# Reordering of the first-use weight preparation in the feed-forward block: scale row, low-rank product, transposes of u and projection ternary weights

A Trainium2 kernel in raw Bass, reviewed for correctness before it was run.

## The reference

~~~python
import numpy as np
import jax
import jax.numpy as jnp
def _softmax(x, axis=-1):
    return jax.nn.softmax(x, axis=axis)
def _gelu(x):
    return jax.nn.gelu(x, approximate=True)
def _silu(x):
    return jax.nn.silu(x)
def _sigmoid(x):
    return jax.nn.sigmoid(x)
def _layernorm(x, axis=-1, eps=1e-05):
    m = jnp.mean(x, axis=axis, keepdims=True)
    v = jnp.var(x, axis=axis, keepdims=True)
    return (x - m) / jnp.sqrt(v + eps)
def _scatter_add(tgt, idx, src, axis=0):
    return tgt.at[idx].add(src)
def _segment_sum(src, seg, n):
    return jax.ops.segment_sum(src, seg, n)
kernel_name = 'mk_hybrid_d1_jaxref_r4_88188e'
def setup_inputs(seed: int=0):
    np.random.seed(seed)
    _w = jnp.asarray
    def _L0_attn_a_setup():
        import jax, jax.numpy as jnp
        import numpy as np
        EPS = 1e-05
        key = jax.random.key(seed)
        ks = jax.random.split(key, 16)
        B, T, D = (8, 512, 256)
        Hh, KD, VD, LR, GLR = (4, 128, 256, 32, 64)
        s = 0.02
        w = lambda k, shape: jax.random.normal(k, shape, jnp.float32) * s
        return {'hidden_states': jax.random.normal(ks[0], (B, T, D), jnp.float32), 'mu_x': w(ks[1], (D,)), 'W_x1': w(ks[2], (5 * LR, D)), 'W_x2': w(ks[3], (D, 5 * LR)), 'x_bias': jnp.zeros((5, D), jnp.float32), 'W_r': w(ks[4], (KD, D)), 'W_k': w(ks[5], (KD, D)), 'W_v': w(ks[6], (VD, D)), 'W_g': w(ks[7], (VD, D)), 'A_w': w(ks[8], (GLR, D)), 'B_w': w(ks[9], (KD, GLR)), 'b_w': jnp.zeros((KD,), jnp.float32), 'bonus': w(ks[10], (Hh, KD // Hh)), 'gn_weight': jnp.ones((VD,), jnp.float32), 'gn_bias': jnp.zeros((VD,), jnp.float32), 'W_o': w(ks[11], (D, VD))}
    _L0_attn_a_in = _L0_attn_a_setup()
    def _L0_attn_b_setup():
        import jax, jax.numpy as jnp
        import numpy as np
        import math
        def _alibi_slopes(n_heads):
            def pow2(n):
                start = 2 ** (-2 ** (-(math.log2(n) - 3)))
                return [start ** i for i in range(n)]
            if math.log2(n_heads).is_integer():
                slopes = pow2(n_heads)
            else:
                closest = 2 ** math.floor(math.log2(n_heads))
                slopes = pow2(closest) + _alibi_slopes(2 * closest).tolist()[0::2][:n_heads - closest]
            return np.asarray(slopes, dtype=np.float32)
        key = jax.random.key(seed)
        ks = jax.random.split(key, 4)
        B, L, D = (2, 512, 256)
        s = 1.0 / math.sqrt(D)
        return {'x': jax.random.normal(ks[0], (B, L, D), jnp.float32), 'Wqkv': jax.random.normal(ks[1], (D, 3 * D), jnp.float32) * s, 'bqkv': jnp.zeros((3 * D,), jnp.float32), 'Wout': jax.random.normal(ks[2], (D, D), jnp.float32) * s, 'bout': jnp.zeros((D,), jnp.float32)}
    _L0_attn_b_in = _L0_attn_b_setup()
    def _L0_ffn_setup():
        import jax, jax.numpy as jnp
        import numpy as np
        def _bitlinear(x, w_latent):
            scale = jax.lax.stop_gradient(jnp.clip(jnp.mean(jnp.abs(w_latent), axis=1, keepdims=True), 1e-05, None))
            tern = jnp.clip(jnp.round(w_latent / scale), -1.0, 1.0)
            w = w_latent + jax.lax.stop_gradient(tern - w_latent)
            return x @ (w * scale).T
        key = jax.random.key(seed)
        ks = jax.random.split(key, 6)
        dim, hidden, rank = (256, 1024, 16)
        B, S = (4, 1024)
        x = jax.random.normal(ks[0], (B, S, dim), dtype=jnp.float32)
        w_fc = 0.02 * jax.random.normal(ks[1], (hidden, dim), dtype=jnp.float32)
        w_proj = 0.02 * jax.random.normal(ks[2], (dim, hidden), dtype=jnp.float32)
        u = 0.02 * jax.random.normal(ks[3], (hidden, rank), dtype=jnp.float32)
        v = 0.02 * jax.random.normal(ks[4], (rank, dim), dtype=jnp.float32)
        fast_b = jax.random.normal(ks[5], (rank, rank), dtype=jnp.float32)
        gate = jnp.float32(0.05)
        return {'x': x, 'fast_b': fast_b, 'w_fc': w_fc, 'w_proj': w_proj, 'u': u, 'v': v, 'gate': gate}
    _L0_ffn_in = _L0_ffn_setup()
    _d = {'L0_attn_a_hidden_states': _L0_attn_a_in['hidden_states'], 'L0_attn_a_mu_x': _L0_attn_a_in['mu_x'], 'L0_attn_a_W_x1': _L0_attn_a_in['W_x1'], 'L0_attn_a_W_x2': _L0_attn_a_in['W_x2'], 'L0_attn_a_x_bias': _L0_attn_a_in['x_bias'], 'L0_attn_a_W_r': _L0_attn_a_in['W_r'], 'L0_attn_a_W_k': _L0_attn_a_in['W_k'], 'L0_attn_a_W_v': _L0_attn_a_in['W_v'], 'L0_attn_a_W_g': _L0_attn_a_in['W_g'], 'L0_attn_a_A_w': _L0_attn_a_in['A_w'], 'L0_attn_a_B_w': _L0_attn_a_in['B_w'], 'L0_attn_a_b_w': _L0_attn_a_in['b_w'], 'L0_attn_a_bonus': _L0_attn_a_in['bonus'], 'L0_attn_a_gn_weight': _L0_attn_a_in['gn_weight'], 'L0_attn_a_gn_bias': _L0_attn_a_in['gn_bias'], 'L0_attn_a_W_o': _L0_attn_a_in['W_o'], 'L0_attn_b_Wqkv': _L0_attn_b_in['Wqkv'], 'L0_attn_b_bqkv': _L0_attn_b_in['bqkv'], 'L0_attn_b_Wout': _L0_attn_b_in['Wout'], 'L0_attn_b_bout': _L0_attn_b_in['bout'], 'L0_ffn_fast_b': _L0_ffn_in['fast_b'], 'L0_ffn_w_fc': _L0_ffn_in['w_fc'], 'L0_ffn_w_proj': _L0_ffn_in['w_proj'], 'L0_ffn_u': _L0_ffn_in['u'], 'L0_ffn_v': _L0_ffn_in['v'], 'L0_ffn_gate': _L0_ffn_in['gate']}
    _x0 = _d['L0_attn_a_hidden_states']
    _d['L0_attn_a_hidden_states'] = jax.random.normal(jax.random.fold_in(jax.random.key(seed), 1), (8, 1024, 256), dtype=_x0.dtype)
    del _x0
    return _d
def reference(L0_attn_a_hidden_states, L0_attn_a_mu_x, L0_attn_a_W_x1, L0_attn_a_W_x2, L0_attn_a_x_bias, L0_attn_a_W_r, L0_attn_a_W_k, L0_attn_a_W_v, L0_attn_a_W_g, L0_attn_a_A_w, L0_attn_a_B_w, L0_attn_a_b_w, L0_attn_a_bonus, L0_attn_a_gn_weight, L0_attn_a_gn_bias, L0_attn_a_W_o, L0_attn_b_Wqkv, L0_attn_b_bqkv, L0_attn_b_Wout, L0_attn_b_bout, L0_ffn_fast_b, L0_ffn_w_fc, L0_ffn_w_proj, L0_ffn_u, L0_ffn_v, L0_ffn_gate):
    def _L0_attn_a_ref(hidden_states, mu_x, W_x1, W_x2, x_bias, W_r, W_k, W_v, W_g, A_w, B_w, b_w, bonus, gn_weight, gn_bias, W_o):
        import jax, jax.numpy as jnp
        import numpy as np
        EPS = 1e-05
        B, T, D = hidden_states.shape
        Hh = bonus.shape[0]
        x = hidden_states
        shifted = jnp.pad(x, ((0, 0), (1, 0), (0, 0)))[:, :T]
        delta = shifted - x
        lr = W_x1.shape[0] // 5
        z = jnp.tanh((x + delta * mu_x) @ W_x1.T).reshape(B, T, 5, lr)
        mus = jnp.einsum('blnr,dnr->blnd', z, W_x2.reshape(D, 5, lr)) + x_bias
        r_mu, w_mu, k_mu, v_mu, g_mu = (mus[:, :, i] for i in range(5))
        r = (x + delta * r_mu) @ W_r.T
        w = jnp.tanh((x + delta * w_mu) @ A_w.T) @ B_w.T + b_w
        k = (x + delta * k_mu) @ W_k.T
        v = (x + delta * v_mu) @ W_v.T
        g = (x + delta * g_mu) @ W_g.T
        K = W_r.shape[0] // Hh
        V = W_v.shape[0] // Hh
        r = r.reshape(B, T, Hh, K)
        k = k.reshape(B, T, Hh, K)
        w = -jnp.exp(w.reshape(B, T, Hh, K))
        v = v.reshape(B, T, Hh, V)
        u = bonus
        def step(S, inp):
            q_t, k_t, v_t, w_t = inp
            kv = k_t[..., :, None] * v_t[..., None, :]
            o_t = jnp.einsum('bhk,bhkv->bhv', q_t, S + u[None, :, :, None] * kv)
            S = jnp.exp(w_t)[..., None] * S + kv
            return (S, o_t)
        S0 = jnp.zeros((B, Hh, K, V), dtype=x.dtype)
        xs = (jnp.swapaxes(r, 0, 1), jnp.swapaxes(k, 0, 1), jnp.swapaxes(v, 0, 1), jnp.swapaxes(w, 0, 1))
        _, o = jax.lax.scan(step, S0, xs)
        o = jnp.swapaxes(o, 0, 1)
        mean = o.mean(-1, keepdims=True)
        var = o.var(-1, keepdims=True)
        o = (o - mean) / jnp.sqrt(var + EPS)
        o = o.reshape(B, T, Hh * V) * gn_weight + gn_bias
        o = o * jax.nn.silu(g)
        return o @ W_o.T
    def _L0_attn_b_ref(x, Wqkv, bqkv, Wout, bout):
        import jax, jax.numpy as jnp
        import numpy as np
        import math
        def _alibi_slopes(n_heads):
            def pow2(n):
                start = 2 ** (-2 ** (-(math.log2(n) - 3)))
                return [start ** i for i in range(n)]
            if math.log2(n_heads).is_integer():
                slopes = pow2(n_heads)
            else:
                closest = 2 ** math.floor(math.log2(n_heads))
                slopes = pow2(closest) + _alibi_slopes(2 * closest).tolist()[0::2][:n_heads - closest]
            return np.asarray(slopes, dtype=np.float32)
        n_heads = 16
        B, L, D = x.shape
        head_dim = D // n_heads
        qkv = (x @ Wqkv + bqkv).reshape(B, L, 3, n_heads, head_dim)
        q, k, v = (qkv[:, :, 0], qkv[:, :, 1], qkv[:, :, 2])
        scores = jnp.einsum('bqhd,bkhd->bhqk', q, k) / math.sqrt(head_dim)
        pos = jnp.arange(L)
        bias = -jnp.abs(pos[None, :] - pos[:, None]).astype(jnp.float32)
        slopes = jnp.asarray(_alibi_slopes(n_heads))
        scores = scores + slopes[None, :, None, None] * bias[None, None]
        probs = jax.nn.softmax(scores, axis=-1)
        out = jnp.einsum('bhqk,bkhd->bqhd', probs, v).reshape(B, L, D)
        return out @ Wout + bout
    def _L0_ffn_ref(x, fast_b, w_fc, w_proj, u, v, gate):
        import jax, jax.numpy as jnp
        import numpy as np
        def _bitlinear(x, w_latent):
            scale = jax.lax.stop_gradient(jnp.clip(jnp.mean(jnp.abs(w_latent), axis=1, keepdims=True), 1e-05, None))
            tern = jnp.clip(jnp.round(w_latent / scale), -1.0, 1.0)
            w = w_latent + jax.lax.stop_gradient(tern - w_latent)
            return x @ (w * scale).T
        h = _bitlinear(x, w_fc) + gate * (x @ v.T @ fast_b.T @ u.T)
        r = jnp.maximum(h, 0.0)
        return _bitlinear(r * r, w_proj)
    x = L0_attn_a_hidden_states
    x = x + _L0_attn_a_ref(_layernorm(x, axis=-1), L0_attn_a_mu_x, L0_attn_a_W_x1, L0_attn_a_W_x2, L0_attn_a_x_bias, L0_attn_a_W_r, L0_attn_a_W_k, L0_attn_a_W_v, L0_attn_a_W_g, L0_attn_a_A_w, L0_attn_a_B_w, L0_attn_a_b_w, L0_attn_a_bonus, L0_attn_a_gn_weight, L0_attn_a_gn_bias, L0_attn_a_W_o)
    x = x + _L0_ffn_ref(_layernorm(x, axis=-1), L0_ffn_fast_b, L0_ffn_w_fc, L0_ffn_w_proj, L0_ffn_u, L0_ffn_v, L0_ffn_gate)
    x = x + _L0_attn_b_ref(_layernorm(x, axis=-1), L0_attn_b_Wqkv, L0_attn_b_bqkv, L0_attn_b_Wout, L0_attn_b_bout)
    x = x + _L0_ffn_ref(_layernorm(x, axis=-1), L0_ffn_fast_b, L0_ffn_w_fc, L0_ffn_w_proj, L0_ffn_u, L0_ffn_v, L0_ffn_gate)
    return x
_drawn_inputs = setup_inputs
def setup_inputs(seed=0):
    import zlib
    import numpy as np
    out = dict(_drawn_inputs(seed))
    spreads = {'L0_attn_a_x_bias': (0.0, 0.379),
     'L0_attn_a_b_w': (0.0, 0.8),
     'L0_attn_a_gn_weight': (1.0, 0.6),
     'L0_attn_a_gn_bias': (0.0, 0.8),
     'L0_attn_b_bqkv': (0.0, 0.28),
     'L0_attn_b_bout': (0.0, 0.1)}
    factors = {'L0_attn_a_mu_x': 8.0,
     'L0_attn_a_W_x1': 7.776,
     'L0_attn_a_W_x2': 7.727,
     'L0_attn_a_A_w': 8.0,
     'L0_attn_a_B_w': 8.0,
     'L0_attn_a_bonus': 8.0,
     'L0_ffn_fast_b': 8.0,
     'L0_ffn_u': 8.0,
     'L0_ffn_v': 8.0}
    for name, (base, spread) in spreads.items():
        noise = np.random.default_rng([zlib.crc32(name.encode()), seed]).standard_normal(out[name].shape)
        drawn = base * np.exp(spread * noise) if base else spread * noise
        out[name] = jnp.asarray(drawn.astype(out[name].dtype))
    for name, factor in factors.items():
        out[name] = (out[name] * factor).astype(out[name].dtype)
    return out
~~~

## The kernel before

This version passed the check below.

Parts that the change does not touch are left out, as marked.

~~~python
import math
from contextlib import ExitStack
import numpy as np
from concourse import mybir
from concourse.bass import AP
F32 = mybir.dt.float32
BF16 = mybir.dt.bfloat16
F32R = mybir.dt.float32r
I32 = mybir.dt.int32
ALU = mybir.AluOpType
ACT = mybir.ActivationFunctionType
AX = mybir.AxisListType
P = 128
BATCH, SEQ, DIM = 8, 1024, 256
KT = DIM // P
TOKENS = BATCH * SEQ
BANK = 512
CHUNK = BANK
CT = CHUNK // P
CHUNKS = TOKENS // CHUNK
EPS = 1e-5
LOWEST = -3.0e38
HEADS_A, KD, VD, LOWRANK, GATERANK, MIXES = 4, 128, 256, 32, 64, 5
HK, HV = KD // HEADS_A, VD // HEADS_A
SUB = 32
BLOCK = 64
NEARBY = 6
LEVEL = [0] + [BLOCK + l * BLOCK // 2 for l in range(NEARBY)]
LEVELS_ADDED = NEARBY - 1
TREE = 7
HIDDEN, RANK = 1024, 16
HT = HIDDEN // P
HEADS, HD, GROUP = 16, 16, 4
GROUPS = HEADS // GROUP
QB = SEQ // P
HALVES = SEQ // BANK
MAIN = 3 * HD
BIASROWS = 2 * QB - 2
SHIFTROW = MAIN + BIASROWS
STACK = SHIFTROW + 2
ROWGROUPS = P // STACK
# ... lines 42 to 45 left out
def constants():
# ... lines 47 to 74 left out
    c["c_unit"] = np.tile(np.eye(STACK), (ROWGROUPS, 1))
# ... lines 76 to 105 left out
def recurrent_mixer(nc, banks, x_in, x_out, d):
    with nc.cleanup_on_exit(), ExitStack() as ctx:
        sb = lambda n, s, dt=F32: ctx.enter_context(nc.sbuf_tensor("a_" + n, s, dt))
        sem = lambda n: nc.alloc_semaphore("a_" + n)
        X_BUFS = 5
# ... lines 111 to 178 left out
        ORDER = (1, 0, 2, 3, 4)
        MIXED = ((0, 0), (1, 0), (0, 1), (1, 1), (2, 0), (3, 0), (2, 1), (3, 1), (4, 0), (4, 1))
        SCALED = [max(i for i, (j, _) in enumerate(MIXED) if j == mix) + 1 for mix in range(MIXES)]
        FIRSTS, WEIGHTS = 4, 6 + 1 + 6 + 4 + 2 * KT
        Z_ROWS = (P, 2 * LOWRANK)
        TURNS = range(-3, CHUNKS + 3)
# ... lines 185 to 197 left out
        def tensor(pe):
# ... lines 199 to 206 left out
            def low_rank(c, m):
# ... lines 208 to 211 left out
                pe.matmul(b[0:rows, :], w_x1[:, 0, m * P:m * P + rows], mixed_x[:, 0, :], start=True, stop=False)
                pe.matmul(b[0:rows, :], w_x1[:, 1, m * P:m * P + rows], mixed_x[:, 1, :], start=False, stop=True).then_inc(z_ready, 1)
            def mix_in(c, first):
                z = zs[c % 2]
                if c == 0 and first == 0:
                    pe.wait_ge(weights_in, 16 * WEIGHTS)
                    pe.wait_ge(readied, 1)
                pe.wait_ge(z_made, 2 * c + 2)
                for i in (first, first + 1):
# ... lines 221 to 226 left out
                    pe.matmul(b, w_x2[rows, n, kt * P:(kt + 1) * P], z[rows, n * LOWRANK // P, :],
                              start=True, stop=True, tile_position=(rows.start, 0)).then_inc(mu_ready, 1)
            def project(c, w, j, name, used_up, ready, rows=P):
                b, (used, n) = ring.take((name, c), used_up)
                pe.wait_ge(used, n)
                pe.wait_ge(*mixed(c, j))
                pe.matmul(b[0:rows, :], w[:, 0, :], mix(j)[:, 0, :], start=True, stop=False)
                pe.matmul(b[0:rows, :], w[:, 1, :], mix(j)[:, 1, :], start=False, stop=True).then_inc(ready, 1)
            def low(c):
                project(c, w_a, 0, "low", (low_made, c + 1), low_ready, GATERANK)
# ... lines 237 to 240 left out
            def decays(c):
                b, (used, n) = ring.take(("w", c), (decay_made, 2 * c + 1))
                pe.wait_ge(used, n)
                pe.wait_ge(low_made, c + 1)
                pe.matmul(b, w_b[:, :], gate_low[:, :], start=True, stop=True).then_inc(w_ready, 1)
            def values(c, h):
                b, (used, n) = ring.take(("v", c, h), (v_made, 2 * c + h + 1))
# ... lines 248 to 255 left out
            def gates(c, m):
# ... lines 257 to 259 left out
                pe.matmul(b, w_g[:, 0, m * P:(m + 1) * P], mix(4)[:, 0, :], start=True, stop=False)
                pe.matmul(b, w_g[:, 1, m * P:(m + 1) * P], mix(4)[:, 1, :], start=False, stop=True).then_inc(g_ready, 1)
            def pair_products(c, i):
                qs, ks = q_up[c % 2], k_up[c % 2]
# ... lines 264 to 270 left out
                for heads in ((0, 2), (1, 3)):
# ... lines 272 to 286 left out
                    if heads[0] == 0:
                        last.then_inc(half_multiplied, 1)
                        b, (used, n) = ring.take(("k", c, i), (k_tok_made, t + 1))
                        pe.wait_ge(used, n)
                        pe.transpose(b[:, 0:P], ks[TREE][:, tok:tok + P], ident[:, :]).then_inc(k_turned, 1)
                        pe.wait_ge(half_multiplied, t + 1)
                last.then_inc(multiplied, 1)
# ... lines 294 to 326 left out
            def project_out(c, i):
# ... lines 328 to 330 left out
                pe.matmul(b[:, 0:DIM], o_t[:, 0, i * P:(i + 1) * P], w_o[:, 0, :], start=True, stop=False)
                pe.matmul(b[:, 0:DIM], o_t[:, 1, i * P:(i + 1) * P], w_o[:, 1, :], start=False, stop=True).then_inc(y_ready, 1)
            pe.wait_ge(first_in, 16 * FIRSTS)
            pe.wait_ge(zeroed, 1)
# ... lines 335 to 369 left out
        def scalar(act):
# ... lines 371 to 374 left out
            def take_turned(c, kt):
# ... lines 376 to 379 left out
                if c >= 1:
                    act.wait_ge(carried, c)
                act.activation(xn_t[c % 2][:, kt, 1:], ring.at["xt", c, kt], ACT.Copy).then_inc(xt_made, 1)
            def take_low_rank(c, m):
                rows = Z_ROWS[m]
# ... lines 385 to 388 left out
            def low(c):
                if c == 0:
                    act.wait_ge(weights_in, 16 * WEIGHTS)
                    act.wait_ge(readied, 1)
                act.wait_ge(low_ready, c + 1)
# ... lines 394 to 403 left out
            def queries(c):
                act.wait_ge(r_ready, c + 1)
                used_up(c - 2)
                act.activation(q[c % 2][:, :], ring.at["r", c], ACT.Copy).then_inc(q_made, 1)
            def keys(c):
                act.wait_ge(k_ready, c + 1)
                used_up(c - 2)
                act.activation(k[c % 2][:, :], ring.at["k", c], ACT.Copy).then_inc(k_made, 1)
            def take_values(c, h):
                two = slice(2 * h, 2 * h + 2)
                act.wait_ge(v_ready, 2 * c + h + 1)
                used_up(c - 2)
                act.activation(v[c % 2][:, two, :], ring.at["v", c, h].rearrange("p (t n) -> p t n", t=2),
                               ACT.Copy).then_inc(v_made, 1)
            def take_gates(c, m):
                act.wait_ge(g_ready, 2 * c + m + 1)
# ... lines 420 to 422 left out
            def level(c, l):
# ... lines 424 to 433 left out
                act.activation(blocks(ks[l + 1][:, :])[:, :, 1, :], blocks(ks[l][:, :])[:, :, 1, :],
                               ACT.Copy).then_inc(tree_act, 1)
            def pair_products(c, i):
                t = CT * c + i
# ... lines 438 to 446 left out
                if t >= 2:
                    act.wait_ge(kv_ready, t - 1)
                act.activation(k_tok[t % 2][:, :], ring.at["k", c, i][:, 0:P], ACT.Copy).then_inc(k_tok_made, 1)
                for at in range(0, P, BLOCK):
                    rows = slice(at, at + BLOCK)
                    last = act.activation(weights[rows, :, rows], near[rows, :, :], ACT.Copy)
                last.then_inc(near_placed, 1)
            def output(c, i):
                act.wait_ge(o_ready, CT * c + i + 1)
                if c >= 2:
                    act.wait_ge(o_turned, 2 * (c - 1))
                act.activation(o_bufs[c % 2][:, i, :], ring.at["o", c, i][:, 0:VD], ACT.Copy).then_inc(o_made, 1)
            def squares(c):
                act.wait_ge(o_made, CT * (c + 1))
# ... lines 461 to 500 left out
        def vector(dve):
# ... lines 502 to 536 left out
            def mix_in(c, first):
                if c == 0 and first == 0:
                    dve.wait_ge(weights_in, 16 * WEIGHTS)
                    get_ready()
                for i in (first, first + 1):
# ... lines 542 to 664 left out
        def gpsimd(pool):
# ... lines 666 to 686 left out
            def level(c, l):
# ... lines 688 to 694 left out
                else:
                    if c == 0:
                        pool.wait_ge(weights_in, 16 * WEIGHTS)
                    pool.wait_ge(k_made, c + 1)
                    pool.wait_ge(decay_made, 2 * c + 2)
# ... lines 700 to 747 left out
        def sync(sp):
# ... lines 749 to 758 left out
            load(0)
            sp.dma_start(ident[:, :], d["c_ident"]).then_inc(first_in, 16)
            sp.dma_start(mu_x[:, :], d["mu_x"]).then_inc(first_in, 16)
            again = slice((MIXES - 1) * LOWRANK, MIXES * LOWRANK)
            sp.dma_start(w_x1[:, :, 0:MIXES * LOWRANK], tiled(d["W_x1"])).then_inc(first_in, 16)
            sp.dma_start(w_x1[:, :, MIXES * LOWRANK:], tiled(d["W_x1"][:, again])).then_inc(first_in, 16)
            for n in range(MIXES):
                r = n * LOWRANK % P
                sp.dma_start(w_x2[r:r + LOWRANK, n, :], d["W_x2"][n * LOWRANK:(n + 1) * LOWRANK, :]).then_inc(weights_in, 16)
            sp.dma_start(w_x2[LOWRANK:2 * LOWRANK, MIXES - 1, :], d["W_x2"][again, :]).then_inc(weights_in, 16)
            sp.dma_start(x_bias[:, :, :], d["x_bias"]).then_inc(weights_in, 16)
            for t, name in ((w_r, "W_r"), (w_k, "W_k"), (w_v, "W_v"), (w_g, "W_g"), (w_o, "W_o"), (w_a, "A_w")):
                sp.dma_start(t[:, :, :], tiled(d[name])).then_inc(weights_in, 16)
            sp.dma_start(w_b[:, :], d["B_w"]).then_inc(weights_in, 16)
            sp.dma_start(b_w[:, :], column(d["b_w"])).then_inc(weights_in, 16)
            sp.dma_start(bonus[:, :], column(d["bonus"].rearrange("h k -> (h k)"))).then_inc(weights_in, 16)
            sp.dma_start(mask[:, :], d["c_mask"]).then_inc(weights_in, 16)
            for kt in range(KT):
                sp.dma_start(gn_w[:, kt:kt + 1], column(d["gn_weight"][kt * P:(kt + 1) * P])).then_inc(weights_in, 16)
                sp.dma_start(gn_b[:, kt:kt + 1], column(d["gn_bias"][kt * P:(kt + 1) * P])).then_inc(weights_in, 16)
            for c in range(1, X_BUFS - 1):
                load(c)
# ... lines 781 to 791 left out
def feed_forward(nc, banks, x_in, x_out, d, tag, prepared):
    with nc.cleanup_on_exit(), ExitStack() as ctx:
        sb = lambda n, s, dt=F32: ctx.enter_context(nc.sbuf_tensor(f"{tag}_{n}", s, dt))
        sem = lambda n: nc.alloc_semaphore(f"{tag}_{n}")
        MAIN_ROWS, HI_ROWS, LO_ROWS = (0, 2 * RANK, 4 * RANK), (0, RANK, 2 * RANK), 4 * RANK
        ROWS = 5 * RANK
        X_BUFS = 5
# ... lines 799 to 838 left out
        if first_use:
# ... lines 840 to 843 left out
            low_product, low_copied, low_split = sem("low_product"), sem("low_copied"), sem("low_split")
            diagonal_made, row_ready, row_made = sem("diagonal_made"), sem("row_ready"), sem("row_made")
        NORMALIZE, UP, DOWN = 8, HT, 2 * CT
        normal, high, back = ([banks[:, i, :] for i in r] for r in (range(2), range(2, 5), range(5, 8)))
        WEIGHTS = 5
        FC_TURNS, PROJ_TURNS = HT, KT * HT // CT
# ... lines 850 to 856 left out
                             *([(NORMALIZE, normalize(c + 2), 1)] if c + 2 < CHUNKS else []))
        def ternary_turns():
            fc_part = [(m, m, 0, KT) for m in range(HT)]
            return fc_part, [(FC_TURNS + m * (HT // CT) + n, m, n * CT, CT) for m in range(KT) for n in range(HT // CT)]
        def tensor(pe):
            def prepare_weights():
                if not first_use:
                    pe.wait_ge(kept_moved, 16 * len(kept))
                    return
                def turn_ternary(turns, first_row):
                    for turn, m, at, count in turns:
                        b, s = banks[:, turn % 5, :], tern[(first_row + m) % 2]
                        pe.wait_ge(tern_made, first_row + m + 1)
                        if turn >= 5:
                            pe.wait_ge(tern_t_made, turn - 4)
                        for i in range(count):
                            last = pe.transpose(b[:, i * P:(i + 1) * P], s[:, (at + i) * P:(at + i + 1) * P], ident[:, :])
                        last.then_inc(tern_turned, 1)
                fc_part, proj_part = ternary_turns()
                pe.wait_ge(x_lo_made, KT)
                turn_ternary(fc_part, 0)
                pe.wait_ge(weights_in, 16 * WEIGHTS)
                pe.wait_ge(u_steps, 5)
                for m in range(HT):
                    if m >= 2:
                        pe.wait_ge(u_t_made, m - 1)
                    pe.transpose(banks[0:ROWS, 5 + m % 2, 0:P], u3[:, m, :], ident[:, :]).then_inc(u_turned, 1)
                for kt in range(KT):
                    if kt:
                        pe.wait_ge(low_copied, 1)
                    pe.matmul(banks[:, 7, 0:RANK], v[:, kt * P:(kt + 1) * P], fast_b[:, :],
                              start=True, stop=True).then_inc(low_product, 1)
                turn_ternary(proj_part, HT)
                for kt in range(KT):
                    pe.wait_ge(diagonal_made, kt + 1)
                    if kt:
                        pe.wait_ge(row_made, 1)
                    pe.matmul(banks[:, 7, 0:P], ones[:, :], diagonal[:, kt, :], start=True, stop=True).then_inc(row_ready, 1)
                pe.wait_ge(tern_t_made, FC_TURNS + PROJ_TURNS)
                pe.wait_ge(row_made, KT)
                pe.wait_ge(low_split, 2)
                pe.wait_ge(u_t_made, HT)
            def normalize(c):
                x_hi, x_lo = x_hi_bufs[c % 2], x_lo_bufs[c % 2]
                yield from steps(3)
                for kt in range(KT):
                    b = normal[(3 * c + kt) % 2]
                    chunk, part = divmod(3 * c + kt - 2, 3)
                    if chunk >= 0 and part == 2:
                        pe.wait_ge(low_made, chunk + 1)
                    elif chunk >= 0:
                        pe.wait_ge(x_lo_made, 2 * chunk + part + 1)
                    for i in range(CT):
                        if kt == 0:
                            pe.wait_ge(xn_made, CT * c + i + 1)
                        last = pe.transpose(b[:, i * P:(i + 1) * P], xn[i][:, kt * P:(kt + 1) * P], ident[:, :])
                    last.then_inc(xn_turned, 1)
                    yield
                if c == 0:
                    prepare_weights()
                yield
                b = normal[(3 * c + 2) % 2]
                pe.wait_ge(x_lo_made, 2 * c + 2)
                passes = [(kt, w, s) for kt in range(KT) for w, s in ((low_by_hi, x_hi), (low_by_lo, x_lo))]
                for n, (kt, w, s) in enumerate(passes):
                    last = pe.matmul(b[0:ROWS, :], w[:, kt, :], s[:, kt, :], start=n == 0, stop=n == len(passes) - 1)
                last.then_inc(low_ready, 1)
                yield from steps(2)
            def up(c):
                x_hi, x_lo, low = x_hi_bufs[c % 2], x_lo_bufs[c % 2], low_bufs[c % 2]
                for m in range(HT):
# ... lines 928 to 934 left out
                    if m == 0:
                        pe.wait_ge(low_made, c + 1)
                    pe.matmul(b, u3_t[:, cols], low[:, :], start=False, stop=True).then_inc(h_ready, 1)
                    yield
            def down(c):
# ... lines 940 to 944 left out
                        pe.wait_ge(y_scaled, use - 2)
                    for m in range(HT):
                        if i == 0:
                            pe.wait_ge(r_lo_made, HT * c + m + 1)
                        pe.matmul(b[:, 0:DIM], r_hi[par][:, m, i * P:(i + 1) * P], proj_t[:, m, :], start=m == 0, stop=False)
                        last = pe.matmul(b[:, 0:DIM], r_lo[par][:, m, i * P:(i + 1) * P], proj_t[:, m, :],
                                         start=False, stop=m == HT - 1)
                        if m == HT // 2:
                            yield
                    last.then_inc(y_ready, 1)
                    yield
            pe.wait_ge(ident_in, 16)
            schedule(down, up, normalize)
        def scalar(act):
            def prepare_weights():
                if not first_use:
                    act.wait_ge(kept_moved, 16 * len(kept))
                    return
                fc_part, proj_part = ternary_turns()
                for out_t, turns in ((fc_t, fc_part), (proj_t, proj_part)):
                    if out_t is proj_t:
                        for m in range(HT):
                            act.wait_ge(u_turned, m + 1)
                            act.activation(u3_t[:, m * P:(m + 1) * P], banks[0:ROWS, 5 + m % 2, 0:P], ACT.Copy).then_inc(u_t_made, 1)
                    for turn, m, at, count in turns:
                        act.wait_ge(tern_turned, turn + 1)
                        act.activation(out_t[:, at:at + count, m * P:(m + 1) * P],
                                       banks[:, turn % 5, 0:count * P].rearrange("p (i n) -> p i n", n=P),
                                       ACT.Copy).then_inc(tern_t_made, 1)
                for kt in range(KT):
                    act.wait_ge(row_ready, kt + 1)
                    act.activation(scale_row[:, kt * P:(kt + 1) * P], banks[:, 7, 0:P], ACT.Copy).then_inc(row_made, 1)
            def normalize(c):
                x_hi, low = x_hi_bufs[c % 2], low_bufs[c % 2]
                yield from steps(3)
                for kt in range(KT):
                    act.wait_ge(xn_turned, 2 * c + kt + 1)
                    if c >= 2:
                        act.wait_ge(h_ready, HT * (c - 1))
                    act.activation(x_hi[:, kt, :], normal[(3 * c + kt) % 2], ACT.Copy).then_inc(x_hi_made, 1)
                    yield
                if c == 0:
                    prepare_weights()
                yield
                act.wait_ge(low_ready, c + 1)
                if c >= 2:
                    act.wait_ge(h_ready, HT * (c - 1))
                act.activation(low[:, :], normal[(3 * c + 2) % 2][0:ROWS, :], ACT.Copy).then_inc(low_hi_made, 1)
                yield from steps(2)
            def up(c):
                for m in range(HT):
                    use = HT * c + m
                    act.wait_ge(h_ready, use + 1)
# ... lines 998 to 1009 left out
        def vector(dve):
            def prepare_weights():
# ... lines 1012 to 1014 left out
                def find_scales(w, rows, cols, scale, first_row, base):
                    these = slice(first_row, first_row + rows)
                    dve.tensor_reduce(scale[:, 0:rows], w[:, :, :], axis=AX.X, op=ALU.add,
                                      apply_absolute_value=True).then_inc(scales, 1)
                    dve.wait_ge(scales, base + 1)
                    dve.tensor_scalar(scale[:, 0:rows], scale[:, 0:rows], 1.0 / (cols * P), 1e-5, ALU.mult, ALU.max).then_inc(scales, 1)
# ... lines 1021 to 1023 left out
                    dve.wait_ge(scales, base + 3)
                def make_ternary(w, rows, cols, first_row, turned):
                    width = cols * P
                    for m in range(rows):
                        use = first_row + m
                        if use % 2:
                            if use >= 2:
                                dve.wait_ge(tern_made, use - 1)
                            dve.tensor_scalar(below[1][:, 0:width], w[:, m, :], lower[:, use:use + 1], None, ALU.is_lt).then_inc(below_made_here, 1)
                            dve.wait_ge(below_made_here, use // 2 + 1)
                        else:
                            dve.wait_ge(below_made, use // 2 + 1)
                        if use >= 2:
                            dve.wait_ge(tern_turned, turned(use - 2))
                        dve.scalar_tensor_tensor(out=tern[use % 2][:, 0:width], in0=w[:, m, :], scalar=upper[:, use:use + 1],
                                                 in1=below[use % 2][:, 0:width], op0=ALU.is_gt, op1=ALU.subtract).then_inc(tern_made, 1)
                turned = lambda use: use + 1 if use < HT else FC_TURNS + (use - HT + 1) * (HT // CT)
                dve.wait_ge(fc_in, 16)
                find_scales(fc, HT, KT, scale_fc, 0, 0)
                make_ternary(fc, HT, KT, 0, turned)
                dve.wait_ge(weights_in, 16 * WEIGHTS)
                find_scales(proj, KT, HT, scale_proj, HT, 3)
                dve.reciprocal(gate_fc[:, :], scale_fc[:, :]).then_inc(u_steps, 1)
                dve.wait_ge(u_steps, 1)
                dve.tensor_scalar(gate_fc[:, :], gate_fc[:, :], gate[:, 0:1], None, ALU.mult).then_inc(u_steps, 1)
                dve.wait_ge(u_steps, 2)
                dve.tensor_tensor(u[:, :, :], u[:, :, :], spread(gate_fc[:, :], RANK), ALU.mult).then_inc(u_steps, 1)
                dve.wait_ge(u_steps, 3)
                dve.tensor_copy(u_hi[:, :, :], u[:, :, :]).then_inc(u_steps, 1)
                dve.wait_ge(u_steps, 4)
                dve.wait_ge(cleared, 1)
                for at in HI_ROWS:
                    dve.tensor_copy(u3[:, :, at:at + RANK], u_hi[:, :, :].bitcast(F32))
                dve.tensor_tensor(u3[:, :, LO_ROWS:LO_ROWS + RANK], u[:, :, :], u_hi[:, :, :].bitcast(F32), ALU.subtract).then_inc(u_steps, 1)
                for kt in range(KT):
                    dve.wait_ge(low_product, kt + 1)
                    dve.tensor_copy(low_in[:, kt, :], banks[:, 7, 0:RANK]).then_inc(low_copied, 1)
                dve.wait_ge(low_copied, KT)
                for at in MAIN_ROWS:
                    dve.tensor_copy(low_by_hi[:, :, at:at + RANK], low_in[:, :, :])
                    last = dve.tensor_copy(low_by_lo[:, :, at:at + RANK], low_in[:, :, :])
                last.then_inc(low_split, 1)
                dve.wait_ge(low_split, 1)
                dve.tensor_tensor(low_by_hi[:, :, RANK:2 * RANK], low_in[:, :, :], low_by_hi[:, :, 0:RANK].bitcast(F32),
                                  ALU.subtract).then_inc(low_split, 1)
                make_ternary(proj, KT, HT, HT, turned)
                for kt in range(KT):
                    dve.tensor_scalar(diagonal[:, kt, :], ident[:, :], scale_proj[:, kt:kt + 1], None, ALU.mult).then_inc(diagonal_made, 1)
                dve.wait_ge(row_made, KT)
            def take_moments(c):
                x = xs[c % X_BUFS]
                dve.wait_ge(x_in_sem[c % X_BUFS], 16 * (c // X_BUFS + 1))
                if c:
                    dve.wait_ge(xn_made, CT * c)
                for i in range(CT):
                    last = dve.bn_stats(stats[:, i, :], x[:, i, :])
                last.then_inc(stats_made, 1)
                dve.wait_ge(stats_made, c + 1)
                for i in range(CT):
                    last = dve.bn_aggr(mean_var[:, i, :], stats[:, i, :])
                last.then_inc(moments, 1)
            def normalize(c):
                x, x_hi, x_lo, low = xs[c % X_BUFS], x_hi_bufs[c % 2], x_lo_bufs[c % 2], low_bufs[c % 2]
                if c == 0:
                    take_moments(c)
                yield
                dve.wait_ge(norm_scale, c + 1)
                if c:
                    dve.wait_ge(xn_turned, 2 * c)
                for i in range(CT):
# ... lines 1094 to 1125 left out
            def down(c):
                for i in range(CT):
# ... lines 1128 to 1130 left out
                    if use >= 2:
                        dve.wait_ge(y_added, use - 1)
                    dve.tensor_tensor(scaled_out[use % 2][:, :], back[use % 3][:, 0:DIM], scale_row[:, :], ALU.mult).then_inc(y_scaled, 1)
                    yield
            schedule(down, up, normalize)
        def gpsimd(pool):
# ... lines 1137 to 1176 left out
            if first_use:
                pool.memset(ones[:, :], 1.0)
                pool.memset(low_by_hi[:, :, :].bitcast(F32), 0.0)
                pool.memset(low_by_lo[:, :, :].bitcast(F32), 0.0)
                pool.memset(u3[:, :, :], 0.0).then_inc(cleared, 1)
            pool.wait_ge(set_up, 1)
            schedule(down, up, normalize)
        def sync(sp):
            def load(c):
                if c < CHUNKS:
                    i = c % X_BUFS
                    if c >= X_BUFS:
                        sp.wait_ge(x_out_sem[i], 16 * (c // X_BUFS))
                    sp.dma_start(xs[i][:, :, :], token_tiles(x_in)[:, c * CT:(c + 1) * CT, :]).then_inc(x_in_sem[i], 16)
            def store(c):
                sp.wait_ge(y_added, CT * (c + 1))
                i = c % X_BUFS
                sp.dma_start(token_tiles(x_out)[:, c * CT:(c + 1) * CT, :], xs[i][:, :, :]).then_inc(x_out_sem[i], 16)
            load(0)
            sp.dma_start(ident[:, :], d["c_ident"]).then_inc(ident_in, 16)
            if first_use:
                sp.dma_start(fc[:, :, :], d["w_fc"].rearrange("(m p) n -> p m n", p=P)).then_inc(fc_in, 16)
                sp.dma_start(proj[:, :, :], d["w_proj"].rearrange("(m p) n -> p m n", p=P)).then_inc(weights_in, 16)
                sp.dma_start(u[:, :, :], d["u"].rearrange("(m p) n -> p m n", p=P)).then_inc(weights_in, 16)
                sp.dma_start(v[:, :], d["v"]).then_inc(weights_in, 16)
                sp.dma_start(fast_b[:, :], d["fast_b"]).then_inc(weights_in, 16)
                sp.dma_start(gate[:, :], d["gate"].to_broadcast([P, 1])).then_inc(weights_in, 16)
                for c in range(1, X_BUFS - 1):
                    load(c)
                sp.wait_ge(tern_t_made, FC_TURNS + PROJ_TURNS)
                sp.wait_ge(u_t_made, HT)
                sp.wait_ge(low_split, 2)
                sp.wait_ge(row_made, KT)
                for name, t in kept.items():
                    prepared[name] = nc.dram_tensor(f"ffn_{name}", t.shape, t.dtype, kind="Internal").ap()
                    sp.dma_start(words(prepared[name]), words(t[:])).then_inc(kept_moved, 16)
            else:
                for name, t in kept.items():
                    sp.dma_start(words(t[:]), words(prepared[name])).then_inc(kept_moved, 16)
                for c in range(1, X_BUFS - 1):
                    load(c)
            for c in range(CHUNKS):
                load(c + X_BUFS - 1)
                store(c)
            for i in range(X_BUFS):
                sp.wait_ge(x_out_sem[i], 16 * len(range(i, CHUNKS, X_BUFS)))
            sp.wait_ge(kept_moved, 16 * len(kept))
        with nc.Block() as block:
            block.tensor(tensor)
            block.scalar(scalar)
            block.vector(vector)
            block.gpsimd(gpsimd)
            block.sync(sync)
def attention(nc, banks, x_in, x_out, d):
    with nc.cleanup_on_exit(), ExitStack() as ctx:
        sb = lambda n, s, dt=F32: ctx.enter_context(nc.sbuf_tensor("b_" + n, s, dt))
        sem = lambda n: nc.alloc_semaphore("b_" + n)
        GW = GROUP * HD
        VW = HD + 1
        SLOT = P // GROUP
        SETS, X_BUFS = 3, 2
        ALL = BATCH * GROUPS
        PAIRS = GROUP // ROWGROUPS
        PARTS = P // STACK
        WIDTH = BANK // 2
        ident, unit = sb("ident", [P, P]), sb("unit", [P, STACK], BF16)
        NEAR = 2 * ROWGROUPS
        NEAR_BLOCKS = 6 * NEAR + 1
# ... lines 1245 to 1268 left out
        P_BUFS = 6
# ... lines 1270 to 1277 left out
        shift_dram = [nc.dram_tensor(f"b_shift_dram{i}", (2, GROUP, SEQ), F32R, kind="Internal").ap() for i in range(2)]
        k_bias = nc.dram_tensor("b_k_bias", (HEADS, BIASROWS, SEQ), F32R, kind="Internal").ap()
# ... lines 1280 to 1303 left out
        QK_WEIGHTS, OUT_WEIGHTS, TABLES = GROUPS + 2, KT + 2, 2 * ROWGROUPS + 2
        misc = Ring([banks[:, i, :] for i in (5, 6, 7)], (cleared, 1))
        STEPS, STACKS, VALUES, NORMALIZE = GROUP * HALVES * QB, 2, QB, 1 + QB
        LEAD, TURN = 16, 2
# ... lines 1308 to 1393 left out
        def tensor(pe):
# ... lines 1395 to 1422 left out
            def bias_of_values():
# ... lines 1424 to 1427 left out
                pe.matmul(m[:, 0:DIM], b_v_wide[:, 0, :], raw_out[:, 0, :], start=True, stop=False)
                pe.matmul(m[:, 0:DIM], b_v_wide[:, 1, :], raw_out[:, 1, :], start=False, stop=True).then_inc(bias_ready, 1)
            def make_values(b):
                x = x_his[b % 2], x_los[b % 2]
# ... lines 1432 to 1453 left out
            def find_maxima():
                pe.wait_ge(tables_cast, 16 * TABLES)
                for g, turn, pair, qb, half, rg in row_turns():
                    if g and turn == TURN:
# ... lines 1458 to 1460 left out
                        pe.transpose(m[0:2 * GROUP * QB, 0:P], row_max[:, :, :].rearrange("p a n -> p (a n)"),
                                     ident[:, :]).then_inc(max_turned, 1)
                    if g < ALL:
                        first, slot = place(g, pair + rg * PAIRS)
# ... lines 1465 to 1469 left out
                        pe.matmul(m, q_stack[rows, slot, qb * P:(qb + 1) * P], k_stack[rows, slot, half * BANK:(half + 1) * BANK],
                                  start=True, stop=True, tile_position=(first, 0)).then_inc(row_scores, 1)
                        yield
                        yield
# ... lines 1474 to 1543 left out
        def scalar(act):
            def normalize(b):
                x_hi = x_his[b % 2]
                yield
                for i in range(0, QB, 2):
# ... lines 1549 to 1553 left out
                    act.activation(x_hi[:, :, i * P:(i + 2) * P], misc.at["xn", b, i].rearrange("p (k n) -> p k n", k=KT),
                                   ACT.Copy).then_inc(x_hi_made, 1)
                    yield
            def make_values(b):
                v = vs[b % 2]
                for i in range(QB):
                    act.wait_ge(v_ready, QB * b + i + 1)
                    if b >= 2:
                        act.wait_ge(weighed, 2 * HALVES * QB * GROUPS * (b - 1))
                    act.activation(v[:, i, :, 0:HD], by_head(misc.at["v", b, i][:, 0:DIM]), ACT.Copy).then_inc(v_made, 1)
                    yield
            def make_stacks(g):
# ... lines 1566 to 1587 left out
            def find_maxima():
                for g, turn, *_ in row_turns():
                    if g and turn == TURN + 1:
                        m = misc.at["turn", g - 1][0:2 * GROUP * QB, 0:P]
                        act.wait_ge(max_turned, g)
                        if g >= 2:
                            act.wait_ge(shift_made, g - 1)
                        act.activation(shift_full[:, :], m, ACT.Copy, scale=-1.0).then_inc(shift_copied, 1)
                    yield
            def weigh(t, use, kb, part):
                if kb == QB - 1 and part:
                    act.wait_ge(weighed, 2 * (t + 1))
                    if use:
                        act.wait_ge(pv_turned, use)
                    act.activation(pv[:, :], values, ACT.Copy).then_inc(pv_made, 1)
            def conclude(g, half):
                b, hg = divmod(g, GROUPS)
# ... lines 1605 to 1607 left out
                for i in range(QB + 1):
                    if i < QB:
# ... lines 1610 to 1613 left out
                        act.activation(att_hi[i % 2][:, :, :], misc.at["att", b, i][:, 0:DIM].rearrange("p (k n) -> p k n", k=KT),
                                       ACT.Copy).then_inc(att_hi_made, 1)
                        if i == 0:
                            continue
                    tile = QB * b + i - 1
                    act.wait_ge(y_ready, tile + 1)
                    if tile >= 2:
                        act.wait_ge(y_added, tile - 1)
                    act.activation(y[tile % 2][:, :], misc.at["y", b, i - 1][:, 0:DIM], ACT.Copy).then_inc(y_made, 1)
                    yield
            def attend(g, rows):
# ... lines 1625 to 1764 left out
        def gpsimd(pool):
# ... lines 1766 to 1771 left out
            def normalize(b):
# ... lines 1773 to 1784 left out
                for i in range(0, QB, 2):
                    turned = 4 * b + i // 2
                    if turned:
                        pool.wait_ge(xn_turned, turned)
                    for j in range(2 if b else 1):
                        pool.tensor_scalar(xn[j][:, :], x[:, i + j, :], minus_mean[:, i + j:i + j + 1], norm_rstd[:, i + j:i + j + 1],
# ... lines 1791 to 1873 left out
        def sync(sp):
# ... lines 1875 to 1944 left out
            follow, finish_tails = tails(weigh, conclude)
            sp.dma_start(ident[:, :], d["c_ident"]).then_inc(ident_in, 16)
            load(0)
            sp.dma_start(raw_qk[:, :, :], tiled(d["Wqkv"][:, 0:2 * DIM])).then_inc(qk_weights_in, 16)
# ... lines 1949 to 1968 left out
def build(nc, d, out):
    with ExitStack() as ctx:
        banks = ctx.enter_context(nc.psum_tensor("banks", [P, 8, BANK], F32))
        between = [nc.dram_tensor(f"x{i}", (BATCH, SEQ, DIM), F32, kind="Internal").ap() for i in range(3)]
# ... lines 1973 to 1977 left out
BY_PARTITION = ("mu_x", "x_bias")
GROUPED = ("Wqkv", "bqkv")
TRANSPOSED = ("W_x1", "W_x2", "W_r", "W_k", "W_v", "W_g", "A_w", "B_w", "W_o", "fast_b")
# ... lines 1981 to 1990 left out
def kernel(**inputs):
# ... lines 1992 to 1995 left out
    for name, a in list(inputs.items()) + list(constants().items()):
# ... lines 1997 to 1999 left out
        d[short] = nc.dram_tensor(short, a.shape, mybir.dt.from_np(a.dtype), kind="ExternalInput").ap()
    out = nc.dram_tensor("out", (BATCH, SEQ, DIM), F32, kind="ExternalOutput").ap()
# ... lines 2002 to 2004 left out
~~~

## The change

The change shortens the serial chain that prepares the feed-forward weights on first use. The diagonal of projection scales is built and broadcast as soon as those scales exist, and the projection ternary weights are made before the low-rank work. Both halves of the scale row share one PSUM bank and one copy, the eight transposes of `u3` are packed four to a bank with two wide copies, and the two low-rank products get their own columns so that the second need not wait for the first to be copied out. Semaphore targets are lowered to match the fewer increments.

~~~diff
--- before.py
+++ after.py
@@ -874,29 +874,26 @@
                         last.then_inc(tern_turned, 1)
                 fc_part, proj_part = ternary_turns()
                 pe.wait_ge(x_lo_made, KT)
                 turn_ternary(fc_part, 0)
-                pe.wait_ge(weights_in, 16 * WEIGHTS)
-                pe.wait_ge(u_steps, 5)
-                for m in range(HT):
-                    if m >= 2:
-                        pe.wait_ge(u_t_made, m - 1)
-                    pe.transpose(banks[0:ROWS, 5 + m % 2, 0:P], u3[:, m, :], ident[:, :]).then_inc(u_turned, 1)
-                for kt in range(KT):
-                    if kt:
-                        pe.wait_ge(low_copied, 1)
-                    pe.matmul(banks[:, 7, 0:RANK], v[:, kt * P:(kt + 1) * P], fast_b[:, :],
-                              start=True, stop=True).then_inc(low_product, 1)
-                turn_ternary(proj_part, HT)
                 for kt in range(KT):
                     pe.wait_ge(diagonal_made, kt + 1)
-                    if kt:
-                        pe.wait_ge(row_made, 1)
-                    pe.matmul(banks[:, 7, 0:P], ones[:, :], diagonal[:, kt, :], start=True, stop=True).then_inc(row_ready, 1)
+                    last = pe.matmul(banks[:, 6, kt * P:(kt + 1) * P], ones[:, :], diagonal[:, kt, :], start=True, stop=True)
+                last.then_inc(row_ready, 1)
+                turn_ternary(proj_part, HT)
+                pe.wait_ge(weights_in, 16 * WEIGHTS)
+                for kt in range(KT):
+                    pe.matmul(banks[:, 7, kt * P:kt * P + RANK], v[:, kt * P:(kt + 1) * P], fast_b[:, :],
+                              start=True, stop=True).then_inc(low_product, 1)
+                pe.wait_ge(u_steps, 5)
+                pe.wait_ge(row_made, 1)
+                for half in range(2):
+                    for i in range(HT // 2):
+                        last = pe.transpose(banks[0:ROWS, 5 + half, i * P:(i + 1) * P], u3[:, half * HT // 2 + i, :], ident[:, :])
+                    last.then_inc(u_turned, 1)
                 pe.wait_ge(tern_t_made, FC_TURNS + PROJ_TURNS)
-                pe.wait_ge(row_made, KT)
                 pe.wait_ge(low_split, 2)
-                pe.wait_ge(u_t_made, HT)
+                pe.wait_ge(u_t_made, 2)
             def normalize(c):
                 x_hi, x_lo = x_hi_bufs[c % 2], x_lo_bufs[c % 2]
                 yield from steps(3)
                 for kt in range(KT):
@@ -962,19 +959,18 @@
                     return
                 fc_part, proj_part = ternary_turns()
                 for out_t, turns in ((fc_t, fc_part), (proj_t, proj_part)):
                     if out_t is proj_t:
-                        for m in range(HT):
-                            act.wait_ge(u_turned, m + 1)
-                            act.activation(u3_t[:, m * P:(m + 1) * P], banks[0:ROWS, 5 + m % 2, 0:P], ACT.Copy).then_inc(u_t_made, 1)
+                        act.wait_ge(row_ready, 1)
+                        act.activation(scale_row[:, :], banks[:, 6, 0:DIM], ACT.Copy).then_inc(row_made, 1)
                     for turn, m, at, count in turns:
                         act.wait_ge(tern_turned, turn + 1)
                         act.activation(out_t[:, at:at + count, m * P:(m + 1) * P],
                                        banks[:, turn % 5, 0:count * P].rearrange("p (i n) -> p i n", n=P),
                                        ACT.Copy).then_inc(tern_t_made, 1)
-                for kt in range(KT):
-                    act.wait_ge(row_ready, kt + 1)
-                    act.activation(scale_row[:, kt * P:(kt + 1) * P], banks[:, 7, 0:P], ACT.Copy).then_inc(row_made, 1)
+                for half in range(2):
+                    act.wait_ge(u_turned, half + 1)
+                    act.activation(u3_t[:, half * BANK:(half + 1) * BANK], banks[0:ROWS, 5 + half, :], ACT.Copy).then_inc(u_t_made, 1)
             def normalize(c):
                 x_hi, low = x_hi_bufs[c % 2], low_bufs[c % 2]
                 yield from steps(3)
                 for kt in range(KT):
@@ -1042,35 +1038,34 @@
                 find_scales(fc, HT, KT, scale_fc, 0, 0)
                 make_ternary(fc, HT, KT, 0, turned)
                 dve.wait_ge(weights_in, 16 * WEIGHTS)
                 find_scales(proj, KT, HT, scale_proj, HT, 3)
+                for kt in range(KT):
+                    dve.tensor_scalar(diagonal[:, kt, :], ident[:, :], scale_proj[:, kt:kt + 1], None, ALU.mult).then_inc(diagonal_made, 1)
                 dve.reciprocal(gate_fc[:, :], scale_fc[:, :]).then_inc(u_steps, 1)
                 dve.wait_ge(u_steps, 1)
                 dve.tensor_scalar(gate_fc[:, :], gate_fc[:, :], gate[:, 0:1], None, ALU.mult).then_inc(u_steps, 1)
                 dve.wait_ge(u_steps, 2)
                 dve.tensor_tensor(u[:, :, :], u[:, :, :], spread(gate_fc[:, :], RANK), ALU.mult).then_inc(u_steps, 1)
                 dve.wait_ge(u_steps, 3)
                 dve.tensor_copy(u_hi[:, :, :], u[:, :, :]).then_inc(u_steps, 1)
+                make_ternary(proj, KT, HT, HT, turned)
                 dve.wait_ge(u_steps, 4)
                 dve.wait_ge(cleared, 1)
                 for at in HI_ROWS:
                     dve.tensor_copy(u3[:, :, at:at + RANK], u_hi[:, :, :].bitcast(F32))
                 dve.tensor_tensor(u3[:, :, LO_ROWS:LO_ROWS + RANK], u[:, :, :], u_hi[:, :, :].bitcast(F32), ALU.subtract).then_inc(u_steps, 1)
                 for kt in range(KT):
                     dve.wait_ge(low_product, kt + 1)
-                    dve.tensor_copy(low_in[:, kt, :], banks[:, 7, 0:RANK]).then_inc(low_copied, 1)
+                    dve.tensor_copy(low_in[:, kt, :], banks[:, 7, kt * P:kt * P + RANK]).then_inc(low_copied, 1)
                 dve.wait_ge(low_copied, KT)
                 for at in MAIN_ROWS:
                     dve.tensor_copy(low_by_hi[:, :, at:at + RANK], low_in[:, :, :])
                     last = dve.tensor_copy(low_by_lo[:, :, at:at + RANK], low_in[:, :, :])
                 last.then_inc(low_split, 1)
                 dve.wait_ge(low_split, 1)
                 dve.tensor_tensor(low_by_hi[:, :, RANK:2 * RANK], low_in[:, :, :], low_by_hi[:, :, 0:RANK].bitcast(F32),
                                   ALU.subtract).then_inc(low_split, 1)
-                make_ternary(proj, KT, HT, HT, turned)
-                for kt in range(KT):
-                    dve.tensor_scalar(diagonal[:, kt, :], ident[:, :], scale_proj[:, kt:kt + 1], None, ALU.mult).then_inc(diagonal_made, 1)
-                dve.wait_ge(row_made, KT)
             def take_moments(c):
                 x = xs[c % X_BUFS]
                 dve.wait_ge(x_in_sem[c % X_BUFS], 16 * (c // X_BUFS + 1))
                 if c:
@@ -1203,11 +1198,11 @@
                 sp.dma_start(gate[:, :], d["gate"].to_broadcast([P, 1])).then_inc(weights_in, 16)
                 for c in range(1, X_BUFS - 1):
                     load(c)
                 sp.wait_ge(tern_t_made, FC_TURNS + PROJ_TURNS)
-                sp.wait_ge(u_t_made, HT)
+                sp.wait_ge(u_t_made, 2)
                 sp.wait_ge(low_split, 2)
-                sp.wait_ge(row_made, KT)
+                sp.wait_ge(row_made, 1)
                 for name, t in kept.items():
                     prepared[name] = nc.dram_tensor(f"ffn_{name}", t.shape, t.dtype, kind="Internal").ap()
                     sp.dma_start(words(prepared[name]), words(t[:])).then_inc(kept_moved, 16)
             else:
~~~

## The check

The check is the build for the chip, then a run in the instruction-level simulator with its race detector on. The run must end, and the outputs must be finite and agree with the reference within bounds. The ways it can end:

A. it passes
B. a data race: two accesses to the same memory (SBUF, PSUM or DRAM) that nothing orders, a PSUM bank conflict among them
C. a semaphore race: a wait that different increments can meet, or an increment or clear that is not ordered with a wait and can change what the wait sees
D. deadlock or hang: instructions wait on each other for ever, whether the build finds the cycle, the simulator stops, or the run times out
E. NaN or inf turns up in an output or on the way
F. wrong values: finite, but they differ from the reference by more than the check allows
G. a read of memory that was never written or still holds another tile's data, or an access out of bounds
H. the build refuses the kernel: no space, an operand or instruction that the hardware rules do not allow, or a check of the builder such as low-precision accumulation
I. the chip stops the program with an error

## The review, before the run

**Bank 7, the low-rank product (least trusted).** The old loop put `pe.wait_ge(low_copied, 1)` before the second matmul. The new loop drops it and writes `banks[:, 7, kt * P:kt * P + RANK]`, so the two products occupy columns 0..15 and 128..143. At fp32 both lie in one 2 KiB bank, on all 128 partitions.

The increment `.then_inc(low_product, 1)` sits on each matmul. VectorE runs `dve.wait_ge(low_product, kt + 1)` and then copies columns 0..15 once the count reaches 1. Nothing holds the kt=1 matmul behind that copy: PE goes straight on, and its next wait, `pe.wait_ge(u_steps, 5)`, comes later. The bytes are disjoint, but PE writes bank 7 while VectorE may read it in the same quadrants.

The Trainium skill's PSUM page calls that a collision whether or not the columns overlap, and asks for ordering by bank × quadrant.

The overlap is plausible in time. After the tenth `tern_made`, VectorE has only four short `u3` operations before it waits on `low_product`. PE has eight transposes first, so VectorE may already be waiting when the first product lands.

The other packed banks are handled differently. Bank 6 increments `row_ready` only on `last`, and each u bank increments `u_turned` only after its fourth transpose.

**Bank 6.** Two scale matmuls write columns 0..255. ScalarE waits `row_ready` 1, copies, and increments `row_made`. PE waits `row_made` 1 before the second half of the u transposes reuses the bank. Safe.

**Bank 5 and `u3_t`.** Four `[80,128]` transposes fill all 512 columns. The index `half * HT // 2 + i` gives 0..3 and 4..7, matching `half * BANK`. ScalarE reads bank 5 while PE writes bank 6. Safe.

**Banks 0–4.** Turns 8..11 use banks 3, 4, 0, 1 and wait for `tern_t_made` 4..7, which the eight fc copies supply. Later users are held by `tern_t_made` 12. Safe.

**`ones`.** PE now reads it before VectorE's wait on `cleared`, so the old ordering chain is gone. Another chain appears to remain. The memset precedes `schedule` on GpSimd; `below_made` is waited on by VectorE, and PE waits on `tern_made`. This relies on GpSimd producing `below` inside its schedule, in code not shown.

**`ident` on VectorE.** `diagonal` is now made earlier. `make_ternary(fc)` has already waited on `tern_turned`, which PE raises only after `ident_in`. Safe.

**`scale_proj`.** `find_scales` ends with `dve.wait_ge(scales, base + 3)`, so the diagonal reads finished values.

**`scale_row` on VectorE.** The final `dve.wait_ge(row_made, KT)` is gone. PE waits `row_made` 1 before any down product, which orders the copy ahead of later use through the down results. SP also waits `row_made` 1 before saving it.

**Counts.** `row_ready` and `row_made` reach 1, `u_turned` and `u_t_made` reach 2, `low_product` and `low_copied` 2, `diagonal_made` 2, `u_steps` 5, `low_split` 2, `tern_t_made` 12. Every visible wait matches.

**Deadlock.** VectorE's projection ternaries need `tern_turned` 7 and 8, both from the fc turns. ScalarE waits on `row_ready`, which PE raises before the projection turns. PE's low-rank products add only `weights_in` to the waits ahead of them on PE, and VectorE raises `diagonal_made` 2 and `tern_made` 10 before it waits on `low_product`. VectorE raises `u_steps` 5 before it waits on `low_product`. No cycle.

**Numerics and shapes.** The arithmetic is unchanged. A second `start=True` in a bank clears written bits but not data, and each packed product is complete in one matmul. All columns read have been written.

The remaining doubt is whether the detector judges PSUM by bank or only by overlapping bytes. If by bank, the missing wait on `low_copied` is enough to stop the run.

A 0.30, B 0.60, C 0.02, D 0.03, E 0.01, F 0.01, G 0.01, H 0.01, I 0.01.

Forecast: B.

## The result

The version failed with a data race.

~~~text
PsumBankConflict: PSUM bank conflict (core 0): DVE READ(banks) and the earlier PE WRITE(banks) both use PSUM bank 7, partitions 0-31, and nothing orders them: the earlier instruction is PE instruction #5172 and engine DVE is only synchronized with PE instructions through #5171. Two engines may not access one 2048-byte PSUM bank within the same 32-partition quadrant at the same time, reads included and whether or not their bytes overlap (here partitions 0-127 on PE and 0-127 on DVE): the bank is one single-ported RAM per partition and the hardware does not arbitrate. On trn2 the NEFF runs to completion and NRT reports TRAINIUM_NC_ERROR_TYPE_PSUM_COLLISION (NRT_EXEC_COMPLETED_WITH_ERR, code 1004), a colliding read can return corrupted data and a colliding Activation or DVE write is mostly dropped; measured for every pairing of a PE write, an Activation read or write and a DVE read or write in one block, clean across quadrants and across banks. Order the two with a semaphore wait, or put them on different banks. (neuron-cc's scheduler fences such pairs, in a pass concourse does not run; Tile serializes the accesses to each PSUM bank.)
Prior Instruction I-12751 :  PE Matmult out=[dt.float32@banks_set+3712:[[4096, 128], [1, 16]]] in=[dt.float32@ffn1_fast_b_set:[[16, 16], [1, 16]], dt.float32@ffn1_v_set+128:[[256, 16], [1, 128]]] start_tensor_calc=True stop_tensor_calc=True tile_size=(32, 128) tile_position=(0, 0)  update:S[ffn1_low_product]++1
Current Instruction I-16073 : DVE TensorCopy wait:S[ffn1_low_product]>=1 out=[dt.float32@ffn1_low_in_set:[[32, 128], [1, 16]]] in=[dt.float32@banks_set+3584:[[4096, 128], [1, 16]]]  update:S[ffn1_low_copied]++1
~~~

## The repair

A later version passed the same check. Against the failing version:

~~~diff
--- before.py
+++ after.py
@@ -1049,19 +1049,19 @@
                 dve.wait_ge(u_steps, 3)
                 dve.tensor_copy(u_hi[:, :, :], u[:, :, :]).then_inc(u_steps, 1)
                 make_ternary(proj, KT, HT, HT, turned)
                 dve.wait_ge(u_steps, 4)
                 dve.wait_ge(cleared, 1)
                 for at in HI_ROWS:
                     dve.tensor_copy(u3[:, :, at:at + RANK], u_hi[:, :, :].bitcast(F32))
                 dve.tensor_tensor(u3[:, :, LO_ROWS:LO_ROWS + RANK], u[:, :, :], u_hi[:, :, :].bitcast(F32), ALU.subtract).then_inc(u_steps, 1)
                 for kt in range(KT):
-                    dve.wait_ge(low_product, kt + 1)
+                    dve.wait_ge(low_product, KT)
                     dve.tensor_copy(low_in[:, kt, :], banks[:, 7, kt * P:kt * P + RANK]).then_inc(low_copied, 1)
                 dve.wait_ge(low_copied, KT)
                 for at in MAIN_ROWS:
                     dve.tensor_copy(low_by_hi[:, :, at:at + RANK], low_in[:, :, :])
                     last = dve.tensor_copy(low_by_lo[:, :, at:at + RANK], low_in[:, :, :])
                 last.then_inc(low_split, 1)
                 dve.wait_ge(low_split, 1)
                 dve.tensor_tensor(low_by_hi[:, :, RANK:2 * RANK], low_in[:, :, :], low_by_hi[:, :, 0:RANK].bitcast(F32),
                                   ALU.subtract).then_inc(low_split, 1)
~~~

## Why

**The fault.** Two matmuls put the low-rank product into bank 7:

`pe.matmul(banks[:, 7, kt * P:kt * P + RANK], v[:, kt * P:(kt + 1) * P], fast_b[:, :],`

Each one carries `.then_inc(low_product, 1)`. VectorE copies the products out under `dve.wait_ge(low_product, kt + 1)`, so the first copy can start when the count is 1, which shows only that the first product is done. The change deleted PE's `if kt:` / `pe.wait_ge(low_copied, 1)` between the two matmuls. PE therefore issues the second product directly after the first, and nothing places it before or after VectorE's first copy.

Deleting that wait was sound for the bytes. The old products shared columns 0:RANK, while the new ones have columns 0..15 and 128..143. It was not sound for the bank, because 512 fp32 columns make one bank and both products lie in it on all 128 partitions.

**How the message fits.** Bank 7 begins at element 7 × 512 = 3584. The prior PE instruction writes at 3712 = 3584 + 128, which is the kt=1 product. The VectorE instruction reads at 3584 with `S[ffn1_low_product]>=1`, which is the kt=0 copy.

No instruction stands between the two matmuls in the code. So "only synchronized with PE instructions through #5171" agrees with the kt=0 product being #5171 and the kt=1 product being #5172. The tool also says that the conflict holds "whether or not their bytes overlap".

**The repair.** One line changes: `dve.wait_ge(low_product, kt + 1)` becomes `dve.wait_ge(low_product, KT)`. With KT = 2, both copies now start after both matmuls are complete, so each pair of a bank 7 write and a bank 7 read is ordered.

The reverse direction was already covered. After these products PE goes to banks 5 and 6, and the waits that end its preparation include `pe.wait_ge(low_split, 2)`. VectorE reaches that count only after `dve.wait_ge(low_copied, KT)`.

This is a cure and not a silencing: it adds the missing order. PE keeps its freedom to issue both products back to back. VectorE gives up only the overlap of its first copy with the second product.

**Unrelated lines.** The repair touches nothing else, and that version passed the check. The scale row in bank 6, the u transposes in banks 5 and 6, the earlier `diagonal`, the earlier projection ternaries and the lowered counts for `row_made` and `u_t_made` therefore stand as the change wrote them.

Putting back `pe.wait_ge(low_copied, 1)` before the second matmul should also order the pair, at the price of stalling PE (not run).

**Not settled.** The message reports missing order. It does not show whether the copy and the matmul overlapped in simulated time, and it gives no wrong output values.

## On a chip

Yes, whenever the kt=1 matmul and the kt=0 copy fall in the same cycles. The Trainium skill's page "PSUM — Partial Sum Buffer" measures a TensorE write against a VectorE read of one bank and quadrant on trn2, disjoint columns included: the run ends with status 1004 and colliding reads mostly return wrong data (less of it for smaller footprints), which here could corrupt `low_in`. That the two really overlap on a chip in this kernel is not run.

## The review in hindsight

The review forecast B and placed it in bank 7, between the kt=1 matmul and the kt=0 copy. The deciding step was to treat the deleted wait as a question of banks and not of bytes: "The bytes are disjoint, but PE writes bank 7 while VectorE may read it in the same quadrants." Comparing bank 7 with banks 5 and 6, where the increment sits only on the last write, made the odd one out plain.

Its one weakness is the closing doubt, "whether the detector judges PSUM by bank or only by overlapping bytes", which left 0.30 on a pass. The page it cited already gives the bank and quadrant as the unit to guard, and the tool message confirms that unit.

The estimate of whether the two would overlap in time did no harm, but the report rests on the shared bank and quadrants and on "nothing orders them", not on overlap in time.

## What to carry to other kernels

When a change gives two results their own columns so that a wait can go, check whether they still share a PSUM bank and quadrant: disjoint columns remove the overwrite but not the bank conflict. Where several writes by one engine are packed into a bank that another engine reads, hold the first read until the last write has completed, by waiting for the full count or, where that engine's writes complete in program order as TensorE's matmuls do, by incrementing only on the last write. Check also that the bank's next writer waits for the last read.
